# A change to a kernel

A Trainium2 kernel in raw Bass. Each change is traced through the code before it is run; then its result is given, and at the end why.

## The inputs

From the reference program:

~~~python
kernel_name = 'mk_decoder_postln_d1_seqx_r4_3ec612'
~~~

The reference program's inputs, by name, type and shape:

~~~text
x: float32 [8, 256, 256]
ctx_1024: float32 [8, 256, 256]
L0_attn_w_qkv: float32 [256, 768]
L0_attn_b_qkv: float32 [768]
L0_attn_w_proj: float32 [256, 256]
L0_attn_b_proj: float32 [256]
L0_xattn_Wq: float32 [256, 256]
L0_xattn_Wk: float32 [256, 256]
L0_xattn_Wv: float32 [256, 256]
L0_xattn_gru_wih: float32 [768, 256]
L0_xattn_gru_whh: float32 [768, 256]
L0_xattn_gru_bih: float32 [768]
L0_xattn_gru_bhh: float32 [768]
L0_xattn_slot_norm_w: float32 [256]
L0_xattn_input_norm_w: float32 [256]
L0_ffn_expert_sel: float32 [16, 256]
L0_ffn_keys: float32 [16, 256, 64]
L0_ffn_values: float32 [16, 64, 256]
L0_ffn_route_scale: float32 [1]
~~~

## The kernel

This version passes the check below. Parts that the changes do not touch are left out, as marked.

~~~python
from contextlib import ExitStack
import concourse.bass as bass
from concourse import mybir
F32, F32R, BF16 = mybir.dt.float32, mybir.dt.float32r, mybir.dt.bfloat16
ALU = mybir.AluOpType
ACT = mybir.ActivationFunctionType
AX = mybir.AxisListType
B, T, D = 8, 256, 256
P = 128
H, DH = 16, 16
NT = T // P
NC = D // P
G3 = 3 * D
NE, EH, TOPK = 16, 64, 4
NH = NE * EH // P
# ... lines 16 to 19 left out
HI, LO = 0, 1
PASSES = ((HI, HI), (HI, LO), (LO, HI))
HI_FIRST = ((HI, HI), (LO, HI), (HI, LO))
# ... lines 23 to 26 left out
CROSS_LINKS = UNITS * 3 + 2 * 2
EXPERT_LINKS = 2 * 11
def head(n):
    pair = 4 * (n // 2 % 2) + n // 4
# ... lines 31 to 38 stand in the diff
            return where.enter_context(nc.sbuf_tensor(name, shape, dt))
        def sem(name):
            return stack.enter_context(nc.semaphore(name))
        events = []
        passed = sem("passed")
        def event(name, per, step=1):
            events.append((sem(name), per * step))
            return events[-1][0]
        ident = sb("ident", [P, P])
# ... lines 48 to 52 left out
        wqkv_hl = sb("wqkv_hl", [P, 2, NC, G3], F32R)
        wproj_hl = sb("wproj_hl", [P, 2, NC, D], F32R)
        qk_w_hl = sb("qk_w_hl", [P, 2, NC, D], F32R)
        v_w_hl = sb("v_w_hl", [P, 2, NC, G3], F32R)
        whhT_hl = sb("whhT_hl", [P, 2, NC, G3], F32R)
# ... lines 58 to 87 stand in the diff
        xT_hl = sb("xT_hl", [P, 2, NC, T], F32R, where=s1)
        q_hl = sb("q_hl", [P, 2, NC, T], F32R, where=s1)
# ... lines 90 to 98 stand in the diff
        row_sum = sb("row_sum", [P, 2, NT, H], where=s1)
        inv_sum = sb("inv_sum", [P, NT, H], where=s1)
        inv_wide = sb("inv_wide", [P, NT, D], where=s1)
        inv_bc = sb("inv_bc", [P, NC, T], where=s1)
        yn = sb("yn", [P, NC, T], where=s1)
        y_hl = sb("y_hl", [P, 2, NC, T], F32R, where=s1)
        u1 = sb("u1", [P, NT, D], where=s1)
        stats1 = sb("stats1", [P, NT, 6], where=s1)
        mv1 = sb("mv1", [P, NT, 2], where=s1)
# ... lines 108 to 111 left out
        c_in = sb("c_in", [P, 2, NT, D], where=s2)
# ... lines 113 to 161 left out
        bank = [stack.enter_context(nc.psum_tensor(f"bank{n}", [P, 512], F32)) for n in range(8)]
        def halves(b):
            return bank[b][:, :].rearrange("p (a n) -> p a n", a=2)
        w_in = [sem(f"w_in{n}") for n in range(6)]
        consts = sem("consts")
        prep_mm = sem("prep_mm")
        prep_out = sem("prep_out")
        prep_act = sem("prep_act")
        prep_pool = sem("prep_pool")
        prep_dve = sem("prep_dve")
        done = [sem(f"phase_done{n}") for n in range(3)]
# ... lines 173 to 190 left out
        c_arr = [event(f"c_arr{j}", 1, 16) for j in range(2)]
# ... lines 192 to 225 left out
        for step in range(H + 2):
# ... lines 227 to 231 left out
        for name, n in ATTN_ORDER:
# ... lines 233 to 238 left out
            else:
                b, signal = {"xT": (0, xT_lo), "q": (1, q_lo), "k": (2, k_lo), "v": (0, v_ok),
# ... lines 241 to 267 left out
        for name, n in EXPERT_ORDER:
            b, signal, per = {"tT": (n, tT_lo, 2), "lg": (2, lg_ok, 2), "lT": (0, lx_ok, 2), "gT": (1 - n, gT_lo, 2),
                              "h": (4 + n % 2, h_relu, 8), "gb": (6 + n % 2, h_ok, 8), "o": (2 + n, u3_ok, 2)}[name]
            jobs3.append(((name, n), b, signal, per, n + 1 + (per if name == "tT" else 0)))
        def bank_free(jobs, i, key, final=False):
# ... lines 273 to 276 left out
            _, _, signal, per, k = before[-1] if before else last
# ... lines 278 to 283 left out
        def transpose4(pe, b, src):
            for c in range(2):
                for t in range(2):
                    mm = pe.transpose(halves(b)[:, c, t * P:(t + 1) * P], src(t, c), ident[:, :])
            return mm
        VG_ROWS = (((0, 2, 0),), ((0, 1, 0), (1, 1, 1)), ((0, 2, 1),))
        def f32(ap):
            return ap.bitcast(F32)
# ... lines 292 to 326 stand in the diff
                    sp.sem_inc(passed, 1)
                    sp.wait_ge(xr_ok, due(2, i, j + 1))
                    sp.sem_inc(passed, 1)
                    sp.dma_start(x_in[:, j, :, :], x[(i + 1) * 2 + j, :, :].rearrange("(t p) d -> p t d", p=P)).then_inc(x_arr[j], 16)
                def operands(n):
                    j = n % 2
                    sp.wait_ge(k_lo, due(2, i, n + 1))
                    sp.sem_inc(passed, 1)
                    sp.wait_ge(q_set, due(2, i, n + 1))
                    sp.sem_inc(passed, 1)
                    for strip in range(4):
                        sp.wait_ge(s_mm, due(32, i, 16 * (n - 1) + 4 * (strip + 1)))
                        sp.sem_inc(passed, 1)
                        rows_in = slice(32 * strip, 32 * strip + 32)
                        for quad, part in enumerate((HI, LO, HI)):
                            sp.dma_start(f32(k_op[32 * quad:32 * quad + 32, :, :]).rearrange("p (c s) t -> p c s t", s=4)[:, :, strip, :],
                                         f32(k_hl[rows_in, j, part, :, :])).then_inc(ops_in[strip], 16)
                        for quad, part in enumerate((HI, HI, LO)):
                            sp.dma_start(f32(q_op[32 * quad:32 * quad + 32, :, :, :]).rearrange("p (c s) e t -> p c s (e t)", s=4)[:, :, strip, :],
                                         f32(q_sep[rows_in, j, part, :, :, :]).rearrange("p c e t -> p c (e t)")
                                         ).then_inc(ops_in[strip], 16)
                if not last:
                    load(0)
                if not first:
# ... lines 351 to 358 stand in the diff
            sp.wait_ge(done[1], 4)
            with sp.Fori(0, PAIRS) as i:
                for j in range(2):
                    sp.wait_ge(cT_mm, due(2, i, j + 1, back=1))
# ... lines 363 to 369 stand in the diff
                    sp.wait_ge(y_ok, due(2, i, j + 1))
                    sp.sem_inc(passed, 1)
                    sp.dma_start(out[i * 2 + j, :, :].rearrange("(t p) d -> p t d", p=P), y_out[:, j, :, :]).then_inc(stored[j], 16)
# ... lines 373 to 375 left out
        def _(pool):
            pool.memset(ident[:, :], 0.0).then_inc(consts, 1)
            pool.memset(mask32[:, :], 0.0).then_inc(consts, 1)
            pool.wait_ge(consts, 2)
            pool.affine_select(out=ident[:, :], in_=ident[:, :], compare_op=ALU.not_equal, fill=1.0,
# ... lines 381 to 384 left out
            pool.tensor_copy(ident16[:, :], ident[:, :]).then_inc(consts, 1)
            for e in range(2):
                pool.tensor_copy(mask16[:, e, :], mask32[:, :]).then_inc(consts, 1)
# ... lines 388 to 401 stand in the diff
            def attention(i, first=False, last=False):
                def residual(j):
                    pool.wait_ge(x_arr[j], due(1, i, 2, step=16))
                    pool.wait_ge(u1_ok, due(2, i, j + 1))
                    for t in range(NT):
                        r = pool.tensor_tensor(xr[:, j, t, :], x_in[:, j, t, :], bp_row[:, :], ALU.add)
                    r.then_inc(xr_ok, 1)
                def values(n):
                    pool.wait_ge(v_ok, due(2, i, n + 1))
                    pool.wait_ge(pv_mm, due(32, i, 16 * n))
                    pool.sem_inc(passed, 1)
# ... lines 413 to 420 left out
                def heads_lo(j):
                    pool.wait_ge(y_hi, due(2, i, j + 1))
                    pool.tensor_tensor(y_hl[:, LO, :, :], yn[:, :, :], f32(y_hl[:, HI, :, :]), ALU.subtract).then_inc(y_lo, 1)
                if not first:
                    values(1)
# ... lines 426 to 429 left out
                if not first:
                    heads_lo(1)
                    rstd(i, var1, rstd1, std1, 2, 1)
                if not last:
# ... lines 434 to 439 stand in the diff
            pool.drain().then_inc(done[1], 1)
            pool.wait_ge(done[1], 4)
            def cross(i, first=False, last=False):
# ... lines 443 to 446 left out
                def next_slots_lo(j):
                    pool.wait_ge(sl_hi, due(6, i, 6 + j + 1))
                    pool.wait_ge(sl_ok, due(8, i, 8 + j + 1))
                    pool.tensor_tensor(slots_hl[:, j, LO, :, :], slots[:, j, :, :],
                                       f32(slots_hl[:, j, HI, :, :]), ALU.subtract).then_inc(sl_lo, 1)
# ... lines 452 to 455 left out
                def attn_lo(u):
                    j = u % 2
                    pool.wait_ge(at_hi, due(UNITS, i, u + 1))
                    pool.tensor_tensor(attn_hl[:, j, LO, :, :], attn[:, j, :, :],
                                                    f32(attn_hl[:, j, HI, :, :]), ALU.subtract).then_inc(at_lo, 1)
                if first:
                    context_scale()
                for u in range(0 if first else UNITS):
# ... lines 464 to 466 left out
                    if u < UNITS - 2:
                        j = u % 2
                        pool.wait_ge(sl_hi, due(6, i, 2 + u + 1))
                        pool.tensor_tensor(slots_hl[:, j, LO, :, :], slots[:, j, :, :],
                                                        f32(slots_hl[:, j, HI, :, :]), ALU.subtract).then_inc(sl_lo, 1)
# ... lines 472 to 486 left out
            pool.drain().then_inc(done[2], 1)
            pool.wait_ge(done[2], 4)
            pool.memset(spread32[:, :, :], 0.0).then_inc(consts, 1)
            pool.memset(f32(gateT_hl[:, :, :]), 0.0).then_inc(consts, 1)
            pool.memset(prb[:, :, NE:], -1.0).then_inc(consts, 1)
            pool.wait_ge(consts, 13)
            for n, off in enumerate((0, 32)):
                rows = spread32[off:off + 32, :, :].rearrange("p c (e m) -> p (c e) m", e=2)
                pool.affine_select(out=rows, in_=rows, compare_op=ALU.not_equal, fill=1.0, base=0,
                                   pattern=[[-1, NE], [0, EH]], channel_multiplier=1).then_inc(consts, 1)
            pool.wait_ge(consts, 15)
            pool.tensor_copy(spread[:, :, :], spread32[:, :, :]).then_inc(consts, 1)
            with pool.Fori(0, PAIRS) as i:
                for j in range(2):
                    for g in range(4):
                        n = 4 * j + g
                        pool.wait_ge(h_hi, due(8, i, n + 1))
                        pool.tensor_tensor(hid_hl[:, j, LO, 2 * g:2 * g + 2, :], hid[:, g, :, :],
                                                       f32(hid_hl[:, j, HI, 2 * g:2 * g + 2, :]), ALU.subtract).then_inc(h_lo, 1)
                for j in range(2):
                    rstd(i, var3, rstd3, std3, j + 1, j)
        @block.scalar
# ... lines 509 to 543 stand in the diff
                    act.wait_ge(v_mm, due(2, i, n))
                    copy(xT_hl[:, HI, :, :], halves(0)).then_inc(xT_hi, 1)
                def queries_hi(n):
                    act.wait_ge(q_mm, due(2, i, n + 1))
                    act.wait_ge(q_set, due(2, i, n))
                    for c in range(NC):
                        r = act.activation(q_hl[:, HI, c, :], halves(1)[:, c, :], ACT.Identity, bias=bq_col[:, c:c + 1])
# ... lines 551 to 558 left out
                def scale_heads(j):
                    act.wait_ge(ib_mm, due(2, i, j + 1))
                    copy(inv_bc[:, :, :], halves(1)).then_inc(ib_ok, 1)
                def heads_hi(j):
                    act.wait_ge(yn_ok, due(2, i, j + 1))
                    copy(y_hl[:, HI, :, :], yn[:, :, :]).then_inc(y_hi, 1)
                def text_out(j):
                    act.wait_ge(x1T_mm, due(2, i, j + 1))
                    copy(x1T[:, :, bass.ds(i * (2 * T) + j * T, T)], halves(1)).then_inc(x1T_ok, 1)
                def exps(step):
                    j, hp = step // 8, step % 8
                    for qt in range(NT):
                        lo, size = (0, P) if qt == 0 else (P, 2 * P)
# ... lines 572 to 578 left out
                def probs_out(step):
# ... lines 580 to 582 left out
                    copy(probT[:, n % 4, :], bank[7][:, 0:SQ]).then_inc(pT_odd, 1)
# ... lines 584 to 612 left out
                    keys_hi(2)
                if i is not FIRST:
                    steps(16, 17)
                    scale_heads(1)
# ... lines 617 to 622 stand in the diff
            act.drain().then_inc(done[1], 1)
            act.wait_ge(done[1], 4)
            def context_squares(r):
                for j in range(2):
                    act.wait_ge(c_arr[j], due(1, r, 2, step=16))
                    for t in range(NT):
                        ins = act.activation(junk[:, j, t, :], c_in[:, j, t, :], ACT.Square, accum_out=c_ss[:, j, t:t + 1])
                    ins.then_inc(c_sq, 1)
            def text_hi(r, j):
                act.wait_ge(cT_mm, due(2, r, 2 + j + 1))
                act.wait_ge(vg_mm, due(6, r, 6 + 3 * j))
                copy(cT_hl[:, HI, :, :], halves(BANK2["cT", j])).then_inc(cT_hi, 1)
# ... lines 635 to 647 left out
            def cross(i, first=False, last=False):
                def next_slots_hi(j):
                    act.wait_ge(hn_mm, due(UNITS, i, 5 + j))
                    copy(slots_hl[:, j, HI, :, :], x1T[:, :, bass.ds((i + 1) * (2 * T) + j * T, T)]).then_inc(sl_hi, 1)
# ... lines 652 to 656 left out
                def scale(u):
                    act.wait_ge(rb_mm, due(UNITS, i, u + 1))
                    copy(rs_bc[:, u % 2, :], bank[1][:, 0:T]).then_inc(rb_ok, 1)
# ... lines 660 to 666 left out
                def attn_hi(u):
                    j = u % 2
                    act.wait_ge(at_ok, due(UNITS, i, u + 1))
                    copy(attn_hl[:, j, HI, :, :], attn[:, j, :, :]).then_inc(at_hi, 1)
# ... lines 671 to 736 left out
            def experts(i, last):
# ... lines 738 to 756 left out
                def hidden_hi(n):
# ... lines 758 to 760 left out
                    copy(hid_hl[:, j, HI, 2 * g:2 * g + 2, :], hid[:, g, :, :]).then_inc(h_hi, 1)
# ... lines 762 to 792 left out
        def _(dve):
            def sub_hi(dst, src, hi):
                return dve.tensor_tensor(dst, src, f32(hi), ALU.subtract)
            prep = [0]
            def step(ins):
                ins.then_inc(prep_dve, 1)
                prep[0] += 1
                dve.wait_ge(prep_dve, prep[0])
            dve.wait_ge(prep_act, 1)
            step(dve.scalar_tensor_tensor(wqkv_hl[:, LO, :, 0:D], st_qkv[:, :, 0:D], float(DH) ** -0.5,
                                          f32(wqkv_hl[:, HI, :, 0:D]), ALU.mult, ALU.subtract))
# ... lines 804 to 838 stand in the diff
                ins.then_inc(chain, 1)
                dve.wait_ge(chain, i * per + next_link())
                dve.sem_inc(passed, 1)
                for t in range(NT):
# ... lines 843 to 845 left out
                dve.tensor_scalar(std[:, 0, :], mv[:, :, 1], LN_EPS, None, ALU.add).then_inc(var, 1)
# ... lines 847 to 854 left out
            def attention(i, last=False):
                links[0] = 0
                def text_lo(n):
                    dve.wait_ge(xT_hi, due(2, i, n + 1))
                    sub_hi(xT_hl[:, LO, :, :], halves(0), xT_hl[:, HI, :, :]).then_inc(xT_lo, 1)
# ... lines 860 to 904 left out
                def heads(j):
                    dve.wait_ge(ib_ok, due(2, i, j + 1))
                    dve.wait_ge(pv_mm, due(32, i, 16 * (j + 1)))
                    dve.tensor_tensor(yn[:, :, :], halves(3), inv_bc[:, :, :], ALU.mult).then_inc(yn_ok, 1)
                def residual(j):
                    dve.wait_ge(pr_mm, due(2, i, j + 1))
                    dve.wait_ge(xr_ok, due(2, i, j + 1))
                    dve.tensor_tensor(u1[:, :, :], halves(2), xr[:, j, :, :], ALU.add).then_inc(u1_ok, 1)
# ... lines 913 to 955 left out
                    values_out(2)
                if i is not FIRST:
                    residual(1)
# ... lines 959 to 964 stand in the diff
            dve.drain().then_inc(done[1], 1)
            dve.wait_ge(done[1], 4)
            def context_mean(r):
                for j in range(2):
                    dve.wait_ge(c_sq, due(2, r, 2 + j + 1))
                    dve.tensor_scalar(c_ms[:, j, :], c_ss[:, j, :], 1.0 / D, RMS_EPS, ALU.mult, ALU.add).then_inc(c_mean, 1)
            def text_lo(r, j):
                dve.wait_ge(cT_hi, due(2, r, 2 + j + 1))
                sub_hi(cT_hl[:, LO, :, :], halves(BANK2["cT", j]), cT_hl[:, HI, :, :]).then_inc(cT_lo, 1)
# ... lines 974 to 986 left out
            def cross(i, first=False, last=False):
# ... lines 988 to 991 left out
                def start(u):
                    dve.wait_ge(sq_ok, due(UNITS, i, u + 1))
                    dve.tensor_tensor(sq[:, 0, :], sq[:, 0, :], sq[:, 1, :], ALU.add).then_inc(sqs_ok, 1)
                def mean_square(u):
                    j = u % 2
                    dve.wait_ge(ss_mm, due(UNITS, i, u + 1))
                    dve.tensor_scalar(s_ms[:, j, :], bank[0][:, 0:NT], RMS_EPS, None, ALU.add).then_inc(ms_ok, 1)
# ... lines 999 to 1013 left out
                def totals(u):
                    dve.wait_ge(tt_mm, due(UNITS, i, u + 1))
                    dve.tensor_scalar(tot[:, :], bank[2][:, 0:T], RMS_EPS, None, ALU.add).then_inc(tt_ok, 1)
# ... lines 1017 to 1113 left out
            def experts(i, last):
# ... lines 1115 to 1118 left out
                def route(j):
# ... lines 1120 to 1131 left out
                    dve.sem_inc(passed, 1)
# ... lines 1133 to 1136 left out
                    dve.tensor_tensor(gate[:, :, :], prb[:, :, 0:NE], prbx[:, :, 0:NE], ALU.subtract).then_inc(expert_chain, 1)
                    dve.wait_ge(expert_chain, i * EXPERT_LINKS + next_link())
                    dve.tensor_reduce(gsum[:, :], gate[:, :, :], AX.X, ALU.add).then_inc(expert_chain, 1)
# ... lines 1140 to 1147 left out
                def gates_lo(j):
                    dve.wait_ge(gT_hi, due(2, i, j + 1))
                    sub_hi(gateT_hl[32:32 + NE, j, :], bank[1 - j][0:NE, 0:T], gateT_hl[0:NE, j, :]).then_inc(gT_lo, 1)
                def gated(n):
                    dve.wait_ge(h_relu, due(8, i, n + 1))
                    dve.wait_ge(gb_mm, due(8, i, n + 1))
                    dve.tensor_tensor(hid[:, n % 4, :, :], halves(6 + n % 2), hid[:, n % 4, :, :], ALU.mult).then_inc(h_ok, 1)
# ... lines 1155 to 1168 left out
                for j in range(2):
                    dve.wait_ge(o_mm, due(2, i, j + 1))
                    dve.wait_ge(y_ok, due(2, i, 1 if j else 2, back=1 - j))
                    dve.tensor_tensor(u3[:, :, :], halves(2 + j), x2[:, bass.ds(i * (2 * NT) + j * NT, NT), :], ALU.add).then_inc(u3_ok, 1)
# ... lines 1173 to 1177 left out
            text_lo(0, 0)
            text_lo(0, 1)
            with dve.Fori(0, PAIRS - 1) as i:
                experts(i, False)
# ... lines 1182 to 1214 stand in the diff
                    pe.wait_ge(read, count)
                    return b
                for name, n in ATTN_ORDER:
                    ahead = name in ("xT", "q", "k", "v") and n == 2
# ... lines 1219 to 1240 left out
                    elif name == "s":
# ... lines 1242 to 1245 left out
                        for qt in range(NT):
                            b = ready_bank(("s", 2 * n + qt))
                            rows = slice(qt * P, (qt + 1) * P)
# ... lines 1249 to 1260 left out
                    elif name == "pv":
# ... lines 1262 to 1265 left out
                        for e in range(2):
# ... lines 1267 to 1271 left out
                            pe.matmul(halves(3)[:, c, P:], v_pad[:, 1, head(at), :], probT[:, at % 4, T:],
                                      start=False, stop=at == H - 1, skip_group_check=True).then_inc(pv_mm, 1)
# ... lines 1274 to 1281 left out
                    elif name == "pr":
                        b = ready_bank((name, n))
                        pe.wait_ge(y_lo, due(2, i, n + 1))
                        for t in range(NT):
                            for c in range(NC):
                                mm = split3(pe, halves(b)[:, t, :], lambda a: y_hl[:, a, c, t * P:(t + 1) * P],
                                            lambda a: wproj_hl[:, a, c, :], c == 0, c == 1)
                        mm.then_inc(pr_mm, 1)
                    else:
                        b = ready_bank((name, n))
# ... lines 1292 to 1297 stand in the diff
            pe.drain().then_inc(done[1], 1)
            pe.wait_ge(done[1], 4)
            def context_text(r, j):
                b, read, count = bank_free(jobs2, r, ("cT", j))
                pe.wait_ge(read, count)
                pe.wait_ge(c_arr[j], due(1, r, 2, step=16))
                transpose4(pe, b, lambda t, c: c_in[:, j, t, c * P:(c + 1) * P]).then_inc(cT_mm, 1)
            def context_keys(r, j):
                pe.wait_ge(cT_lo, due(2, r, 2 + j + 1))
                b, read, count = bank_free(jobs2, r, ("kT", j))
                pe.wait_ge(read, count)
# ... lines 1309 to 1313 left out
            def context_values(r, j):
                for g in range(3):
                    b, read, count = bank_free(jobs2, r, ("vg", 3 * j + g))
                    pe.wait_ge(read, count)
# ... lines 1318 to 1323 left out
            def cross(i, first=False, last=False):
                def start(u):
                    j = u % 2
                    b, read, count = bank_free(jobs2, i, ("ss", u))
                    pe.wait_ge(read, count)
# ... lines 1329 to 1332 left out
                    b, read, count = bank_free(jobs2, i, ("sc", u))
                    pe.wait_ge(read, count)
# ... lines 1335 to 1344 left out
                    b, read, count = bank_free(jobs2, i, ("rb", u))
                    pe.wait_ge(read, count)
# ... lines 1347 to 1351 left out
                def state(u):
                    j = u % 2
                    for n, name in enumerate(("r", "z", "hn")):
                        b, read, count = bank_free(jobs2, i, (name, u))
                        pe.wait_ge(read, count)
                        for m in range(NC):
                            cols = slice(n * D + m * P, n * D + (m + 1) * P)
# ... lines 1359 to 1362 left out
                def totals(u):
                    j = u % 2
                    b, read, count = bank_free(jobs2, i, ("tt", u))
# ... lines 1366 to 1371 left out
                def inputs(u):
# ... lines 1373 to 1375 left out
                    for n, b, ev in ((0, 4, r_mm), (2, 7, xn_mm), (1, 5, z_mm)):
                        if n == 2:
                            b, read, count = bank_free(jobs2, i, ("xn", u))
# ... lines 1379 to 1388 left out
                def text(j):
                    b, read, count = bank_free(jobs2, i, ("uT", j), last)
# ... lines 1391 to 1432 left out
            def experts(i, last):
                for name, n in EXPERT_ORDER:
                    if name == "tT" and last:
                        continue
                    b, read, count = bank_free(jobs3, i, (name, n))
                    pe.wait_ge(read, count)
# ... lines 1439 to 1448 left out
                    elif name == "lT":
                        pe.wait_ge(lg_ok, due(2, i, j + 1))
                        pe.sem_inc(passed, 1)
# ... lines 1452 to 1471 left out
                    else:
                        pe.wait_ge(h_lo, due(8, i, 4 * j + 4))
                        for t in range(NT):
                            for m in range(NH):
                                mm = split3(pe, halves(b)[:, t, :], lambda a: hid_hl[:, j, a, m, t * P:(t + 1) * P],
                                            lambda a: values_hl[:, a, m, :], m == 0, m == NH - 1)
# ... lines 1478 to 1480 left out
                text(j)
            pe.wait_ge(consts, 16)
            with pe.Fori(0, PAIRS - 1) as i:
# ... lines 1484 to 1505 stand in the diff
~~~

## The check

Each version is built for the chip and then run in the instruction-level simulator with its race detector on. The run must end, and the outputs must be finite and agree with the reference within bounds. A version can fail by a data race, a semaphore race, a deadlock, NaN or inf, wrong values, a read of memory that it has not written, or a refusal by the build. The simulator fills memory that was never written with NaN and refuses most reads of bytes that still belong to an earlier tile.

## Change 1, to the kernel above

~~~diff
--- before.py
+++ after.py
@@ -31,8 +31,7 @@
     return 2 * pair + n % 2
 def due(per, i, k, back=0, step=1):
     return (i * per + (1 - back) * per + k) * step
-def decoder_layer(nc, x, ctx_in, w_qkv, b_qkv, w_proj, b_proj, wq, wk, wv, wih, whh, bih, bhh,
-                  slot_w, input_w, expert_sel, keys, values, route_scale, out):
+def decoder_layer(nc, x, ctx, w_qkv, w_proj, wq, wk, wv, wihT, whhT, eselT, keys, values, cols, lines, out):
     stack = ExitStack()
     with stack:
         def sb(name, shape, dt=F32, where=stack):
@@ -58,30 +57,18 @@
         eselT_hl = sb("eselT_hl", [P, 2, NC, NE], F32R)
         keys_hl = sb("keys_hl", [P, 2, NC, NE * EH], F32R)
         values_hl = sb("values_hl", [P, 2, NH, D], F32R)
-        bq_col = sb("bq_col", [P, 2 * NC])
-        bv_row = sb("bv_row", [P, D])
-        bp_row = sb("bp_row", [P, D])
-        bih_col = sb("bih_col", [P, 6])
-        bhh_col = sb("bhh_col", [P, 6])
+        cols_sb = sb("cols_sb", [P, 21])
+        lines_sb = sb("lines_sb", [P, 2, D])
+        bq_col, bih_col, bhh_col = cols_sb[:, 0:4], cols_sb[:, 4:10], cols_sb[:, 10:16]
+        slot_col, input_col, route_col = cols_sb[:, 16:18], cols_sb[:, 18:20], cols_sb[:, 20:21]
+        bv_row, bp_row = lines_sb[:, 0, :], lines_sb[:, 1, :]
         brz_col = sb("brz_col", [P, 4])
-        slot_col = sb("slot_col", [P, NC])
-        input_col = sb("input_col", [P, NC])
-        route_col = sb("route_col", [P, 1])
         member = sb("member", [P, 2])
+        sk = ExitStack()
+        st_keys = sb("st_keys", [P, NC, NE * EH], where=sk)
+        st_values = sb("st_values", [P, NH, D], where=sk)
+        sk.close()
         x1T = sb("x1T", [P, NC, B * T])
-        s0 = ExitStack()
-        st_qkv = sb("st_qkv", [P, NC, G3], where=s0)
-        st_proj = sb("st_proj", [P, NC, D], where=s0)
-        st_wq = sb("st_wq", [P, NC, D], where=s0)
-        st_wk = sb("st_wk", [P, NC, D], where=s0)
-        st_wv = sb("st_wv", [P, NC, D], where=s0)
-        st_ih = sb("st_ih", [P, 6, D], where=s0)
-        st_hh = sb("st_hh", [P, 6, D], where=s0)
-        st_ihT = sb("st_ihT", [P, NC, G3], where=s0)
-        st_keys = sb("st_keys", [P, NC, NE * EH], where=s0)
-        st_values = sb("st_values", [P, NH, D], where=s0)
-        st_esel = sb("st_esel", [NE, D], where=s0)
-        s0.close()
         s1 = ExitStack()
         x_in = sb("x_in", [P, 2, NT, D], where=s1)
         xr = sb("xr", [P, 2, NT, D], where=s1)
@@ -90,9 +77,21 @@
         q_sep = sb("q_sep", [P, 2, 2, NC, 2, T], F32R, where=s1)
         k_hl = sb("k_hl", [P, 2, 2, NC, T], F32R, where=s1)
         v_sb = sb("v_sb", [P, 2, NT, D], where=s1)
+        v_pad = sb("v_pad", [P, NT, H, P], where=s1)
         k_op = sb("k_op", [3 * 32, H // 2, T], F32R, where=s1)
+        sq_ = ExitStack()
+        st_qkv = sb("st_qkv", [P, NC, G3], where=sq_)
+        sq_.close()
         q_op = sb("q_op", [3 * 32, H // 2, 2, T], F32R, where=s1)
-        v_pad = sb("v_pad", [P, NT, H, P], where=s1)
+        s0 = ExitStack()
+        st_proj = sb("st_proj", [P, NC, D], where=s0)
+        st_wq = sb("st_wq", [P, NC, D], where=s0)
+        st_wk = sb("st_wk", [P, NC, D], where=s0)
+        st_wv = sb("st_wv", [P, NC, D], where=s0)
+        st_ihT = sb("st_ihT", [P, NC, G3], where=s0)
+        st_hhT = sb("st_hhT", [P, NC, G3], where=s0)
+        st_esel = sb("st_esel", [P, NC, NE], where=s0)
+        s0.close()
         prob = sb("prob", [P, 2, 2, SQ], where=s1)
         probT = sb("probT", [P, 4, SQ], where=s1)
         neg_max = sb("neg_max", [P, H // 2, NT, 2], where=s1)
@@ -292,35 +291,10 @@
         block = stack.enter_context(nc.Block())
         @block.sync
         def _(sp):
-            for signal, count in events:
-                sp.sem_inc(signal, count)
             def rows(w, n):
                 return w.rearrange("(c p) n -> p c n", p=P)
-            with nc.allow_non_contiguous_dma("biases by column"):
-                sp.dma_start(st_qkv[:, :, :], rows(w_qkv, NC)).then_inc(w_in[0], 16)
-                sp.dma_start(st_hh[:, :, :], rows(whh, 6)).then_inc(w_in[1], 16)
-                sp.dma_start(st_ih[:, :, :], rows(wih, 6)).then_inc(w_in[4], 16)
-                sp.dma_start(bq_col[:, :], b_qkv[0:2 * D].rearrange("(c p) -> p c", p=P)).then_inc(w_in[0], 16)
-                sp.dma_start(bv_row[:, :], b_qkv[2 * D:3 * D].partition_broadcast(P)).then_inc(w_in[0], 16)
-                sp.dma_start(bp_row[:, :], b_proj.partition_broadcast(P)).then_inc(w_in[0], 16)
-                sp.dma_start(st_esel[:, :], expert_sel).then_inc(w_in[5], 16)
-                sp.dma_start(st_wk[:, :, :], rows(wk, NC)).then_inc(w_in[5], 16)
-                sp.dma_start(st_wq[:, :, :], rows(wq, NC)).then_inc(w_in[5], 16)
-                sp.dma_start(st_wv[:, :, :], rows(wv, NC)).then_inc(w_in[5], 16)
-                sp.dma_start(bih_col[:, :], bih.rearrange("(c p) -> p c", p=P)).then_inc(w_in[2], 16)
-                sp.dma_start(bhh_col[:, :], bhh.rearrange("(c p) -> p c", p=P)).then_inc(w_in[2], 16)
-                sp.dma_start(slot_col[:, :], slot_w.rearrange("(c p) -> p c", p=P)).then_inc(w_in[2], 16)
-                sp.dma_start(input_col[:, :], input_w.rearrange("(c p) -> p c", p=P)).then_inc(w_in[2], 16)
-                sp.dma_start(route_col[:, :], route_scale.partition_broadcast(P)).then_inc(w_in[2], 16)
-                sp.dma_start(st_proj[:, :, :], rows(w_proj, NC)).then_inc(w_in[3], 16)
-                for c in range(NC):
-                    sp.dma_start(st_keys[:, c, :].rearrange("p (e h) -> p e h", e=NE),
-                                 keys[:, c * P:(c + 1) * P, :].rearrange("e p h -> p e h")).then_inc(w_in[3], 16)
-                sp.dma_start(st_values[:, :, :],
-                             values.rearrange("e h v -> (e h) v").rearrange("(c p) v -> p c v", p=P)
-                             ).then_inc(w_in[3], 16)
-            sp.wait_ge(prep_act, 2)
-            sp.wait_ge(prep_dve, 2)
+            sp.dma_start(st_qkv[:, :, :], rows(w_qkv, NC)).then_inc(w_in[0], 16)
+            sp.dma_start(cols_sb[:, :], cols).then_inc(w_in[0], 16)
             def attention(i, first=False, last=False):
                 def load(j):
                     sp.wait_ge(xT_mm, due(2, i, j + 1))
@@ -351,8 +325,13 @@
                     operands(1)
                 if not last:
                     load(1)
+                if first:
+                    sp.dma_start(st_keys[:, :, :], rows(keys, NC)).then_inc(w_in[3], 16)
+                if not last:
                     operands(2)
             attention(-1, first=True)
+            sp.dma_start(st_values[:, :, :], rows(values, NH)).then_inc(w_in[3], 16)
+            sp.wait_ge(done[0], 4)
             with sp.Fori(0, PAIRS - 1) as i:
                 attention(i)
             attention(PAIRS - 1, last=True)
@@ -363,7 +342,7 @@
                     sp.sem_inc(passed, 1)
                     sp.wait_ge(c_sq, due(2, i, j + 1, back=1))
                     sp.sem_inc(passed, 1)
-                    sp.dma_start(c_in[:, j, :, :], ctx_in[i * 2 + j, :, :].rearrange("(t p) d -> p t d", p=P)).then_inc(c_arr[j], 16)
+                    sp.dma_start(c_in[:, j, :, :], ctx[i * 2 + j, :, :].rearrange("(t p) d -> p t d", p=P)).then_inc(c_arr[j], 16)
             sp.wait_ge(done[2], 4)
             with sp.Fori(0, PAIRS) as i:
                 for j in range(2):
@@ -388,14 +367,9 @@
             pool.memset(mean_col[:, :], 1.0 / D).then_inc(consts, 1)
             pool.memset(half_neg[:, :], -0.5).then_inc(consts, 1)
             pool.wait_ge(consts, 9)
-            for n, (part, staged) in enumerate(((wproj_hl, st_proj), (keys_hl, st_keys))):
-                pool.wait_ge(prep_act, 16 + n)
-                pool.tensor_tensor(part[:, LO, :, :], staged[:, :, :], f32(part[:, HI, :, :]), ALU.subtract).then_inc(prep_pool, 1)
-            pool.wait_ge(prep_pool, 2)
-            pool.drain().then_inc(done[0], 1)
-            pool.wait_ge(done[0], 4)
             pool.memset(v_pad[:, :, :, :], 0.0).then_inc(consts, 1)
             pool.wait_ge(consts, 10)
+            pool.wait_ge(w_in[1], 16)
             def rstd(i, var, ev, std, k, slot):
                 pool.wait_ge(var, due(2, i, k))
                 pool.tensor_tensor(std[:, 1, :], std[:, 0, :], half_neg[:, :], ALU.pow).then_inc(ev, 1)
@@ -434,6 +408,12 @@
                     values(2)
                     residual(1)
             attention(-1, first=True)
+            for n, (part, staged) in enumerate(((wproj_hl, st_proj), (keys_hl, st_keys))):
+                pool.wait_ge(prep_act, (6, 8)[n])
+                pool.tensor_tensor(part[:, LO, :, :], staged[:, :, :], f32(part[:, HI, :, :]), ALU.subtract).then_inc(prep_pool, 1)
+            pool.wait_ge(prep_pool, 2)
+            pool.drain().then_inc(done[0], 1)
+            pool.wait_ge(done[0], 4)
             with pool.Fori(0, PAIRS - 1) as i:
                 attention(i)
             attention(PAIRS - 1, last=True)
@@ -509,35 +489,37 @@
         def _(act):
             def copy(dst, src, **kw):
                 return act.activation(dst, src, ACT.Copy, **kw)
-            act.wait_ge(w_in[0], 64)
+            def rows(w, n):
+                return w.rearrange("(c p) n -> p c n", p=P)
+            act.dma_start(lines_sb[:, :, :], lines.rearrange("p (a n) -> p a n", a=2)).then_inc(w_in[1], 16)
+            act.dma_start(st_wk[:, :, :], rows(wk, NC)).then_inc(w_in[5], 16)
+            act.dma_start(st_wq[:, :, :], rows(wq, NC)).then_inc(w_in[5], 16)
+            act.dma_start(st_wv[:, :, :], rows(wv, NC)).then_inc(w_in[4], 16)
+            act.dma_start(st_ihT[:, :, :], rows(wihT, NC)).then_inc(w_in[4], 16)
+            act.dma_start(st_hhT[:, :, :], rows(whhT, NC)).then_inc(w_in[2], 16)
+            act.dma_start(st_proj[:, :, :], rows(w_proj, NC)).then_inc(w_in[2], 16)
+            act.dma_start(st_esel[:, :, :], rows(eselT, NC)).then_inc(w_in[2], 16)
+            act.wait_ge(w_in[0], 32)
             copy(wqkv_hl[:, HI, :, 0:D], st_qkv[:, :, 0:D], scale=float(DH) ** -0.5).then_inc(prep_act, 1)
             copy(wqkv_hl[:, HI, :, D:], st_qkv[:, :, D:]).then_inc(prep_act, 1)
-            for c in range(NC):
-                for half, blocks in enumerate((slice(0, 4 * P), slice(4 * P, G3))):
-                    act.wait_ge(prep_mm, 2 * c + half + 1)
-                    copy(whhT_hl[:, HI, c, blocks], bank[2 * c + half][:, 0:blocks.stop - blocks.start]).then_inc(prep_act, 1)
-            for c in range(NC):
-                for half, blocks in enumerate((slice(0, 4 * P), slice(4 * P, G3))):
-                    act.wait_ge(prep_mm, 4 + 2 * c + half + 1)
-                    copy(st_ihT[:, c, blocks], bank[4 + 2 * c + half][:, 0:blocks.stop - blocks.start]).then_inc(prep_act, 1)
-            act.wait_ge(prep_mm, 9)
-            copy(eselT_hl[:, HI, :, :], bank[0][:, 0:NC * NE].rearrange("p (c e) -> p c e", c=NC)).then_inc(prep_act, 1)
-            act.wait_ge(w_in[2], 80)
-            for c in range(NC):
-                act.wait_ge(prep_mm, 10 + c)
-                act.activation(qk_w_hl[:, HI, c, :], bank[1 + c][:, 0:D], ACT.Identity, scale=input_col[:, c:c + 1]).then_inc(prep_act, 1)
-            for c in range(NC):
-                if c == 1:
-                    act.wait_ge(w_in[3], 64)
-                    copy(wproj_hl[:, HI, :, :], st_proj[:, :, :]).then_inc(prep_act, 1)
-                    copy(keys_hl[:, HI, :, :], st_keys[:, :, :]).then_inc(prep_act, 1)
-                    copy(values_hl[:, HI, :, :], st_values[:, :, :]).then_inc(prep_act, 1)
-                for half, blocks in enumerate((slice(0, 4 * P), slice(4 * P, G3))):
-                    act.wait_ge(prep_mm, 12 + 2 * c + half)
-                    act.activation(v_w_hl[:, HI, c, blocks], bank[3 + 2 * c + half][:, 0:blocks.stop - blocks.start],
-                                   ACT.Identity, scale=input_col[:, c:c + 1]).then_inc(prep_act, 1)
-            act.drain().then_inc(done[0], 1)
-            act.wait_ge(done[0], 4)
+            def prepare():
+                for c in range(NC):
+                    act.wait_ge(prep_mm, 1)
+                    act.activation(qk_w_hl[:, HI, c, :], halves(7)[:, c, :], ACT.Identity, scale=input_col[:, c:c + 1]).then_inc(prep_act, 1)
+                act.wait_ge(w_in[2], 48)
+                copy(whhT_hl[:, HI, :, :], st_hhT[:, :, :]).then_inc(prep_act, 1)
+                copy(wproj_hl[:, HI, :, :], st_proj[:, :, :]).then_inc(prep_act, 1)
+                copy(eselT_hl[:, HI, :, :], st_esel[:, :, :]).then_inc(prep_act, 1)
+                act.wait_ge(w_in[3], 32)
+                copy(keys_hl[:, HI, :, :], st_keys[:, :, :]).then_inc(prep_act, 1)
+                for c in range(NC):
+                    for half, blocks in enumerate((slice(0, 4 * P), slice(4 * P, G3))):
+                        act.wait_ge(prep_mm, 2 + 2 * c + half)
+                        act.activation(v_w_hl[:, HI, c, blocks], bank[3 + 2 * c + half][:, 0:blocks.stop - blocks.start],
+                                       ACT.Identity, scale=input_col[:, c:c + 1]).then_inc(prep_act, 1)
+                copy(values_hl[:, HI, :, :], st_values[:, :, :]).then_inc(prep_act, 1)
+                act.drain().then_inc(done[0], 1)
+                act.wait_ge(done[0], 4)
             def attention(i, last=False):
                 def text_hi(n):
                     act.wait_ge(xT_mm, due(2, i, n + 1))
@@ -617,6 +599,7 @@
                     heads_hi(1)
                     text_out(1)
             attention(FIRST)
+            prepare()
             with act.Fori(0, PAIRS - 1) as i:
                 attention(i)
             attention(PAIRS - 1, last=True)
@@ -804,35 +787,31 @@
             dve.wait_ge(prep_act, 2)
             step(sub_hi(wqkv_hl[:, LO, :, D:], st_qkv[:, :, D:], wqkv_hl[:, HI, :, D:]))
             step(dve.tensor_scalar(bq_col[:, 0:NC], bq_col[:, 0:NC], float(DH) ** -0.5, None, ALU.mult))
-            for c in range(NC):
-                for half, blocks in enumerate((slice(0, 4 * P), slice(4 * P, G3))):
-                    dve.wait_ge(prep_act, 3 + 2 * c + half)
-                    step(sub_hi(whhT_hl[:, LO, c, blocks], bank[2 * c + half][:, 0:blocks.stop - blocks.start], whhT_hl[:, HI, c, blocks]))
-            dve.drain().then_inc(prep_out, 1)
-            dve.wait_ge(w_in[2], 80)
-            step(dve.tensor_tensor(brz_col[:, :], bih_col[:, 0:4], bhh_col[:, 0:4], ALU.add))
-            step(dve.tensor_scalar(brz_col[:, :], brz_col[:, :], 0.5, None, ALU.mult))
-            step(dve.tensor_scalar(slot_col[:, :], slot_col[:, :], float(D) ** -0.5, None, ALU.mult))
             dve.wait_ge(consts, 9)
             for e in range(2):
                 step(dve.tensor_reduce(member[:, e:e + 1], ident[:, :].rearrange("p (h e d) -> p e h d", e=2, d=DH)[:, e, :, :],
                                        AX.XY, ALU.add))
-            dve.wait_ge(prep_act, 11)
-            step(sub_hi(eselT_hl[:, LO, :, :], bank[0][:, 0:NC * NE].rearrange("p (c e) -> p c e", c=NC), eselT_hl[:, HI, :, :]))
-            for c in range(NC):
-                dve.wait_ge(prep_act, 12 + c)
-                step(dve.scalar_tensor_tensor(qk_w_hl[:, LO, c, :], bank[1 + c][:, 0:D], input_col[:, c:c + 1],
-                                              f32(qk_w_hl[:, HI, c, :]), ALU.mult, ALU.subtract))
-            for c in range(NC):
-                if c == 1:
-                    dve.wait_ge(prep_act, 18)
-                    step(sub_hi(values_hl[:, LO, :, :], st_values[:, :, :], values_hl[:, HI, :, :]))
-                for half, blocks in enumerate((slice(0, 4 * P), slice(4 * P, G3))):
-                    dve.wait_ge(prep_act, (14, 19)[c] + half)
-                    step(dve.scalar_tensor_tensor(v_w_hl[:, LO, c, blocks], bank[3 + 2 * c + half][:, 0:blocks.stop - blocks.start],
-                                                  input_col[:, c:c + 1], f32(v_w_hl[:, HI, c, blocks]), ALU.mult, ALU.subtract))
-            dve.drain().then_inc(done[0], 1)
-            dve.wait_ge(done[0], 4)
+            step(dve.tensor_tensor(brz_col[:, :], bih_col[:, 0:4], bhh_col[:, 0:4], ALU.add))
+            step(dve.tensor_scalar(brz_col[:, :], brz_col[:, :], 0.5, None, ALU.mult))
+            step(dve.tensor_scalar(slot_col[:, :], slot_col[:, :], float(D) ** -0.5, None, ALU.mult))
+            def prepare():
+                for c in range(NC):
+                    dve.wait_ge(prep_act, 4)
+                    step(dve.scalar_tensor_tensor(qk_w_hl[:, LO, c, :], halves(7)[:, c, :], input_col[:, c:c + 1],
+                                                  f32(qk_w_hl[:, HI, c, :]), ALU.mult, ALU.subtract))
+                dve.wait_ge(prep_act, 5)
+                step(sub_hi(whhT_hl[:, LO, :, :], st_hhT[:, :, :], whhT_hl[:, HI, :, :]))
+                dve.wait_ge(prep_act, 7)
+                step(sub_hi(eselT_hl[:, LO, :, :], st_esel[:, :, :], eselT_hl[:, HI, :, :]))
+                for c in range(NC):
+                    for half, blocks in enumerate((slice(0, 4 * P), slice(4 * P, G3))):
+                        dve.wait_ge(prep_act, 9 + 2 * c + half)
+                        step(dve.scalar_tensor_tensor(v_w_hl[:, LO, c, blocks], bank[3 + 2 * c + half][:, 0:blocks.stop - blocks.start],
+                                                      input_col[:, c:c + 1], f32(v_w_hl[:, HI, c, blocks]), ALU.mult, ALU.subtract))
+                dve.wait_ge(prep_act, 13)
+                step(sub_hi(values_hl[:, LO, :, :], st_values[:, :, :], values_hl[:, HI, :, :]))
+                dve.drain().then_inc(done[0], 1)
+                dve.wait_ge(done[0], 4)
             def moments(i, chain, per, src, stats, mv, std, var):
                 for t in range(NT):
                     ins = dve.bn_stats(stats[:, t, :], src(t))
@@ -959,6 +938,7 @@
                     norm(1)
                     assert links[0] == ATTN_LINKS
             attention(FIRST)
+            prepare()
             with dve.Fori(0, PAIRS - 1) as i:
                 attention(i)
             attention(PAIRS - 1, last=True)
@@ -1182,33 +1162,24 @@
             experts(PAIRS - 1, True)
         @block.tensor
         def _(pe):
+            for signal, count in events:
+                pe.sem_inc(signal, count)
             pe.wait_ge(consts, 9)
-            for n, (w, arrived) in enumerate(((st_hh, w_in[1]), (st_ih, w_in[4]))):
-                pe.wait_ge(arrived, 16)
+            def prepare():
+                pe.wait_ge(w_in[5], 32)
                 for c in range(NC):
-                    for half in range(2):
-                        for q in range(4 if half == 0 else 2):
-                            mm = pe.transpose(bank[4 * n + 2 * c + half][:, q * P:(q + 1) * P],
-                                              w[:, 4 * half + q, c * P:(c + 1) * P], ident[:, :])
+                    for o in range(NC):
+                        mm = pe.matmul(halves(7)[:, c, :], st_wk[:, o, c * P:(c + 1) * P], st_wq[:, o, :], start=o == 0, stop=o == 1)
+                mm.then_inc(prep_mm, 1)
+                pe.wait_ge(w_in[4], 32)
+                for c in range(NC):
+                    for b, lo, size in ((3 + 2 * c, 0, 512), (4 + 2 * c, 512, 256)):
+                        for o in range(NC):
+                            mm = pe.matmul(bank[b][:, 0:size], st_wv[:, o, c * P:(c + 1) * P], st_ihT[:, o, lo:lo + size],
+                                           start=o == 0, stop=o == 1)
                         mm.then_inc(prep_mm, 1)
-            pe.wait_ge(prep_out, 1)
-            pe.wait_ge(prep_act, 10)
-            pe.wait_ge(w_in[5], 64)
-            for c in range(NC):
-                mm = pe.transpose(bank[0][:, c * NE:(c + 1) * NE], st_esel[:, c * P:(c + 1) * P], ident[0:NE, 0:NE])
-            mm.then_inc(prep_mm, 1)
-            for c in range(NC):
-                for o in range(NC):
-                    mm = pe.matmul(bank[1 + c][:, 0:D], st_wk[:, o, c * P:(c + 1) * P], st_wq[:, o, :], start=o == 0, stop=o == 1)
-                mm.then_inc(prep_mm, 1)
-            for c in range(NC):
-                for b, lo, size in ((3 + 2 * c, 0, 512), (4 + 2 * c, 512, 256)):
-                    for o in range(NC):
-                        mm = pe.matmul(bank[b][:, 0:size], st_wv[:, o, c * P:(c + 1) * P], st_ihT[:, o, lo:lo + size],
-                                       start=o == 0, stop=o == 1)
-                    mm.then_inc(prep_mm, 1)
-            pe.drain().then_inc(done[0], 1)
-            pe.wait_ge(done[0], 4)
+                pe.drain().then_inc(done[0], 1)
+                pe.wait_ge(done[0], 4)
             def attention(i, last=False):
                 def ready_bank(key):
                     b, read, count = bank_free(jobs1, i, key, last)
@@ -1292,6 +1263,7 @@
                         pe.wait_ge(x1_ok, due(2, i, n + 1))
                         transpose4(pe, b, lambda t, c: u1[:, t, c * P:(c + 1) * P]).then_inc(x1T_mm, 1)
             attention(FIRST)
+            prepare()
             with pe.Fori(0, PAIRS - 1) as i:
                 attention(i)
             attention(PAIRS - 1, last=True)
@@ -1484,22 +1456,35 @@
                 experts(i, False)
             experts(PAIRS - 1, True)
         s3.close()
-_INS = ['x', 'ctx_1024', 'L0_attn_w_qkv', 'L0_attn_b_qkv', 'L0_attn_w_proj', 'L0_attn_b_proj', 'L0_xattn_Wq',
-        'L0_xattn_Wk', 'L0_xattn_Wv', 'L0_xattn_gru_wih', 'L0_xattn_gru_whh', 'L0_xattn_gru_bih', 'L0_xattn_gru_bhh',
-        'L0_xattn_slot_norm_w', 'L0_xattn_input_norm_w', 'L0_ffn_expert_sel', 'L0_ffn_keys', 'L0_ffn_values',
-        'L0_ffn_route_scale']
+def laid_out(inputs):
+    import numpy as _np
+    def of(name):
+        return _np.asarray(inputs[name])
+    def by_column(name):
+        return of(name).reshape(-1, P).T
+    cols = [by_column('L0_attn_b_qkv')[:, 0:2 * NC], by_column('L0_xattn_gru_bih'), by_column('L0_xattn_gru_bhh'),
+            by_column('L0_xattn_slot_norm_w'), by_column('L0_xattn_input_norm_w'),
+            _np.broadcast_to(of('L0_ffn_route_scale'), (P, 1))]
+    lines = [_np.broadcast_to(of('L0_attn_b_qkv')[2 * D:], (P, D)), _np.broadcast_to(of('L0_attn_b_proj'), (P, D))]
+    return {
+        'x': of('x'), 'ctx': of('ctx_1024'), 'w_qkv': of('L0_attn_w_qkv'), 'w_proj': of('L0_attn_w_proj'),
+        'wq': of('L0_xattn_Wq'), 'wk': of('L0_xattn_Wk'), 'wv': of('L0_xattn_Wv'),
+        'wihT': of('L0_xattn_gru_wih').T, 'whhT': of('L0_xattn_gru_whh').T, 'eselT': of('L0_ffn_expert_sel').T,
+        'keys': of('L0_ffn_keys').transpose(1, 0, 2).reshape(D, NE * EH), 'values': of('L0_ffn_values').reshape(NE * EH, D),
+        'cols': _np.concatenate(cols, axis=1), 'lines': _np.concatenate(lines, axis=1),
+    }
 def kernel(**inputs):
     import numpy as _np
     import concourse.bacc as _bacc
     from concourse import mybir as _mybir
     from concourse.bass_utils import run_bass_kernel_spmd as _run
     nc = _bacc.Bacc("TRN2", target_bir_lowering=False, num_devices=1)
-    arrays, args = {}, []
-    for name in _INS:
-        a = _np.ascontiguousarray(inputs[name])
+    arrays, args = {}, {}
+    for name, a in laid_out(inputs).items():
+        a = _np.ascontiguousarray(a)
         arrays[f"in_{name}_dram"] = a
-        args.append(nc.dram_tensor(f"in_{name}_dram", a.shape, _mybir.dt.from_np(a.dtype), kind="ExternalInput").ap())
-    args.append(nc.dram_tensor("out_dram", (B, T, D), _mybir.dt.float32, kind="ExternalOutput").ap())
-    decoder_layer(nc, *args)
+        args[name] = nc.dram_tensor(f"in_{name}_dram", a.shape, _mybir.dt.from_np(a.dtype), kind="ExternalInput").ap()
+    args["out"] = nc.dram_tensor("out_dram", (B, T, D), _mybir.dt.float32, kind="ExternalOutput").ap()
+    decoder_layer(nc, **args)
     r = _run(nc, [arrays], core_ids=[0])
     return r.results[0]["out_dram"]
~~~

### Trace

1. The diff in order.
- The signature takes host-laid `ctx`, `wihT`, `whhT`, `eselT`, `cols`, `lines`.
- Bias columns become slices of `cols_sb` [P,21] and `lines_sb` [P,2,D]. `st_keys` and `st_values` are placed under `x1T`.
- `v_pad` moves ahead of `k_op`. `st_qkv` lies under `q_op`; the other staging tiles lie after `q_op`.
- SP loses the event increments, most loads and the waits on `prep_act` and `prep_dve`. It issues keys inside the first `attention`, values after it, then waits `done[0]`.
- Pool clears `v_pad` early, waits `w_in[1]`, and prepares `wproj_hl` and `keys_hl` after its first `attention`.
- ACT issues eight loads. ACT, DVE and PE get `prepare()` after `attention(FIRST)`, using banks 3 to 7, `prep_mm`, `prep_act`, `prep_dve`.
- PE makes the event increments. The host function lays out arrays by name.

2. Does staging under `x1T` fit and end in time? `st_keys` is 2·1024·4 = 8192 bytes and `st_values` 8·256·4 = 8192, together 16384. `x1T` is 2·2048·4 = 16384. Its printed writer in attention, `text_out`, has its call for j=1 under `i is not FIRST`; the j=0 call is left out. Later trips start after `act.wait_ge(done[0], 4)`, and the staging readers (ACT, Pool, DVE) each drain before incrementing it.

3. Can `q_op` be written while `st_qkv` is read? ACT reads it for `prep_act` 1 and 2; DVE reads it in two `step` calls, each waited on. SP's `operands(2)` waits `k_lo` at due(2,-1,3)=3, which needs one real increment beyond the initial 2. That key low part is computed from a product that needs `xT_lo`, which DVE makes after these steps. Closed through that chain.

4. The s0 tiles take 2+2+2+2+6+6 KiB plus 128 bytes, 20608 bytes, after `q_op`. With SQ = 384, `prob` and `probT` fill 12 KiB, then come `neg_max`, `row_sum`, `inv_sum` (512 bytes), `inv_wide`, `inv_bc`, `yn` (6 KiB) and part of `y_hl`. These belong to scores and heads. The first trip works ahead on `xT`, `q`, `k`, `v` with n == 2, and the late score and head calls are guarded by `i is not FIRST`. Some guards are left out; nothing printed touches these buffers before `done[0]`. `v_pad` is now below all staging, so its early memset meets no load.

5. Arrival counts. `w_in[0]`: qkv and cols, 32, awaited 32 by ACT. `w_in[1]`: lines, 16. `w_in[5]`: wk, wq, 32. `w_in[4]`: wv, wihT, 32. `w_in[2]`: whhT, proj, esel, 48. `w_in[3]`: keys, values, 32. Each wait takes the full sum, as the Trainium skill's DMA page requires, where only the full count shows that the data landed.

6. `prep_act` by hand: qkv 1, 2; qk_w 3, 4; whh 5; wproj 6; esel 7; keys 8; v_w 9 to 12; values 13. DVE waits 1, 2, then 4, 5, 7, 9+2c+half = 9..12, 13. Pool waits 6 and 8. All match their writers.

7. `prep_mm`: PE increments once after both column groups of bank 7, then four times for banks 3, 4, 5, 6. ACT waits 1, then 2, 3, 4, 5. Could ACT and DVE meet in bank 7? DVE waits `prep_act` 4, after both ACT reads. In bank 3 DVE waits 9, after ACT's read; ACT moves on to bank 4. The second `start` in bank 7 clears bits in the zero region, but the first group is complete, and the skill's PSUM page says data stays. The first trip's printed banks are xT 0, q 1, k 2, v 0, so 3 to 7 are free.

8. Do event increments from PE race with real ones? SP's first `load(0)` waits `xT_mm` 1 and `xr_ok` 1. No real `xr_ok` can precede: Pool needs `x_arr` 32, the initial 16 plus a DMA that follows this wait. `load(1)` waits 2, after the initial 2 was seen. ACT begins with `xT_mm` 3, made by PE after all its `sem_inc` calls; DVE follows `xT_hi`. Real increments are downstream of PE. No early satisfaction appears.

9. Does PE need a replacement for its old `done[0]` wait before using `wqkv_hl`? It needs `xT_lo` for the products, and DVE signals that after both LO halves are complete and `prep_act` 2 seen. `bq_col` scaling precedes on the same chain, so ACT's bias in `queries_hi` is the scaled one. `member` is also ready by then.

10. Who reads `lines_sb`? `bp_row` is read by Pool's `residual`, after its own `w_in[1]` wait. `bv_row` has its reader in left-out lines. If Pool adds it in `values`, the same wait covers it. If DVE adds it in `values_out`, no printed DVE wait ahead of the first trip's call covers `w_in[1]`: the `consts` 9 increments come before Pool's wait. The deciding lines are left out; this stays an open doubt.

11. Deadlock? ACT's `prepare` waits for values, issued after SP's `operands(2)`. That needs `k_lo`, `q_set` and `s_mm` at due(32,-1,32)=32, the initial 32. All come from first-trip work before any `prepare`. SP's `done[0]` wait needs four drains: Pool, ACT, DVE, PE, all present. No cycle.

12. Host layouts: `wihT` [256,768] read as (c p) n gives `st_ihT[p,c,n]`, what the transposes produced. Keys transposed (1,0,2) and reshaped give column e·64+h. `cols` has 4+6+6+2+2+1 = 21 columns, matching the slices. The low part of `whhT_hl` is source minus high part, as before.

13. The riskiest new accesses are first-trip reads without the old barrier. `wqkv_hl` is closed by DVE's `step` waits before `xT_lo`; `bv_row` is the one not visibly closed. Counts, banks and overlays agree, so the forecast is a pass, with a data race on `bv_row` as the alternative.

Verdict before the run: it passes the check (chance of passing: 73 in 100).

### Result

The version passed the check. It also gave the right result on a Trainium2 chip.

## Why change 1 passed

A near version failed with a data race:

~~~text
PsumBankConflict: PSUM bank conflict (core 0): DVE READ(bank7) and the earlier Activation READ(bank7) both use PSUM bank 7, partitions 0-31, and nothing orders them: the earlier instruction is Activation instruction #17 and engine DVE is only synchronized with Activation instructions through #16.
Prior Instruction I-675 : ACT Activation wait:S[prep_mm]>=1 out=[dt.float32r@qk_w_hl_set+256:[[1024, 128], [1, 256]]] in=[dt.float32@bank7_set+256:[[512, 128], [1, 256]], 0, dt.float32@cols_sb_set+19:[[21, 128], [1, 1]], 0] func=ActivationFunctionType.Identity  update:S[prep_act]++1
[cut]
~~~

From that version to this one:

~~~diff
--- before.py
+++ after.py
@@ -797,5 +797,5 @@
             def prepare():
                 for c in range(NC):
-                    dve.wait_ge(prep_act, 3 + c)
+                    dve.wait_ge(prep_act, 4)
                     step(dve.scalar_tensor_tensor(qk_w_hl[:, LO, c, :], halves(7)[:, c, :], input_col[:, c:c + 1],
                                                   f32(qk_w_hl[:, HI, c, :]), ALU.mult, ALU.subtract))
~~~

The tightest place is PSUM bank 7 in `prepare()`. The product for both columns now sits in one bank, `halves(7)[:, c, :]`. PE increments `prep_mm` once, so ACT reads both halves after `act.wait_ge(prep_mm, 1)`, back to back, raising `prep_act` to 3 and 4. DVE reads the same bank.

The line that keeps them apart is `dve.wait_ge(prep_act, 4)`: DVE enters bank 7 only when both ACT reads have completed. The near version had `dve.wait_ge(prep_act, 3 + c)`. At c = 0 that is 3, met after the first ACT read, while the second, the message's I-675 (`bank7_set+256`, `qk_w_hl_set+256`), may still be running. The message says so: DVE is synchronized with Activation only through #16, and #17 reads the bank. The addresses differ, but the bank and partitions are shared.

The rule comes from the message and from the Trainium skill's PSUM page: two engines may not access one bank and quadrant at once, reads against reads included. In the kernel before the change each column had its own bank, `bank[1 + c]`, so DVE on bank 1 after `prep_act` 12 did not meet ACT on bank 2. Banks 3 to 6 keep that one-bank-per-count pattern. The near version on a chip: not run.

The trace in hindsight. Step 7 decided it: it asks whether ACT and DVE meet in bank 7 and closes it with "DVE waits `prep_act` 4, after both ACT reads". The counts of step 6 support it: qk_w 3 and 4, whh 5, wproj 6, esel 7, keys 8, v_w 9 to 12, values 13. One remark is false: step 4 says that `v_pad` is now below all staging, but `st_keys` and `st_values` lie under `x1T`, which is allocated before `v_pad`. They do not overlap `v_pad`, and `st_qkv` and the s0 tiles are allocated after it, so the conclusion that its early memset meets no load stands. Steps 2, 4 and 10 rest partly on left-out lines, and step 10 left open which engine reads `bv_row` and under which wait. The pass with the race detector on settles that no unordered access to it was found in this version; the chip run gave the right result.

To carry over. When two products that had a PSUM bank each are packed into one bank, check that a second engine's wait counts every access of the first engine to that bank, reads of the other half included, and not just the access to its own columns.
